# A change to a kernel

A Trainium2 kernel in raw Bass. Each change is traced through the code before it is run; then its result is given, and at the end why.

## The inputs

From the reference program:

~~~python
kernel_name = 'mk_adaln_attn_ffn_d1_seqx_r8_65ba74'
~~~

The reference program's inputs, by name, type and shape:

~~~text
x: float32 [4, 256, 256]
fside_BxSxS_0: float32 [4, 256, 256]
cond_512: float32 [4, 64]
L0_cond_w: float32 [256]
L0_cond_u: float32 [256]
L0_attn_Wq: float32 [256, 2048]
L0_attn_Wk: float32 [256, 512]
L0_attn_Wv: float32 [256, 512]
L0_attn_Wg: float32 [2048, 4]
L0_attn_Wd: float32 [512, 4]
L0_attn_Wo: float32 [2048, 256]
L0_cond2_w: float32 [256]
L0_cond2_u: float32 [256]
L0_ffn_gate_weight: float32 [64, 256]
L0_ffn_gate_up_weights: float32 [64, 256, 192]
L0_ffn_down_weights: float32 [64, 96, 256]
~~~

## The kernel

This version passes the check below. Parts that the changes do not touch are left out, as marked.

~~~python
from contextlib import ExitStack
import numpy as np
import concourse.bass as bass
from concourse import mybir
ALU = mybir.AluOpType
ACT = mybir.ActivationFunctionType
AX = mybir.AxisListType
F32 = mybir.dt.float32
F32R = mybir.dt.float32r
U32 = mybir.dt.uint32
I32 = mybir.dt.int32
SP_ENGINE = mybir.EngineType.SP
PE_ENGINE = mybir.EngineType.PE
ACT_ENGINE = mybir.EngineType.Activation
DVE_ENGINE = mybir.EngineType.DVE
P = 128
KIB = 1024
SLAB = 219 * KIB + 512
BIG = float(2.0 ** 100)
FLT_MIN = float(np.finfo(np.float32).tiny)
FLT_BIG = 3.0e38
EXP_CAP = 30.0
SIG_CAP = 88.0
BANK = 512
def adaln_attn_ffn(nc, x_t, side_t, cond, wu_t, wq_l, wk_l, wv_l, wq_t, wv_t, wgd_l, wo_l, gw_t, experts, out):
    _, NB, CC, T = side_t.shape
    C = CC * P
    NT = NB * T
    NTB = NT // P
    TB = T // P
    HD = P
    H = wq_l.shape[2] // HD
    KV = wk_l.shape[2] // HD
    G = H // KV
    NE = gw_t.shape[2]
    EW = experts.shape[2]
    I2 = (EW - C) // CC
    I = I2 // 2
    TD = cond.shape[1]
    TOPK = 8
    SCALE = float(HD) ** -0.5
    NU = NB * KV
    RW = C + 4
    CAP = NT
    HALF = NT // 2
    R = P // 2
    MORE = P
    NMORE = CAP // R - 1
    NROW = 10
    NCOPY = 4
    LOADS = 16
    PER = NE // LOADS
    NOUT = 6
    NPAIR = NT * TOPK
    assert C == 256 and T == 256 and G == 4 and NTB == 8 and TOPK == 8
    assert NE + (NT * TOPK - NE) // R <= NE + MORE and NE % (2 * LOADS) == 0
    bias_d = nc.dram_tensor("bias_rows", [NB, KV, T], F32, kind="Internal").ap()
    empty_d = nc.dram_tensor("empty_rows", [NB, KV, T], F32, kind="Internal").ap()
    slot_d = nc.dram_tensor("slot_rows", [NE * CAP, RW], F32, kind="Internal").ap()
    pair_d = nc.dram_tensor("pair_rows", [NPAIR, C], F32, kind="Internal").ap()
    with ExitStack() as ctx:
        slab_base = [0]
        slab = ctx.enter_context(nc.sbuf_tensor("slab", [P, SLAB // 4], F32))
        base = nc.sbuf_base - SLAB
        def at(name, shape, off, dt=F32):
            return nc.alloc_sbuf_tensor_at(name, shape, dt, offset=base + off)
        def sem(name):
            return ctx.enter_context(nc.semaphore(name))
        ps = ctx.enter_context(nc.psum_tensor("ps", [P, 8, BANK], F32))
        o = 0
        def take(n):
            nonlocal o
            r = o
            o += n
            return r
# ... lines 76 to 81 left out
        def tiny(name, shape):
            n = int(np.prod(shape[1:])) * 4
            t = at(name, shape, so[0])
            so[0] += (n + 31) // 32 * 32
            assert so[0] <= small + 2 * KIB + 256
            return t
# ... lines 88 to 130 left out
        eukv = at("eukv", [P, CC, T], take(2 * KIB))
        nf = at("nf", [P, CC, T], take(2 * KIB))
        df = at("df", [P, CC, T], take(2 * KIB))
# ... lines 134 to 181 left out
        before = at("before", [P, 3, NE], row_off)
# ... lines 183 to 208 left out
        xrow = [at(f"xrow{i}", [P, RW], take(row_size) if i < 3 else (i - 3) * row_size) for i in range(NROW)]
# ... lines 210 to 235 left out
        cond_sum = sem("cond_sum")
# ... lines 237 to 253 left out
        tri_zero, consts_ready, pad_set, ids_set = sem("tri_zero"), sem("consts_ready"), sem("pad_set"), sem("ids_set")
        h2_turned, x2_turned, rows_x, x2_copied = (sem(n) for n in ("h2_turned", "x2_turned", "rows_x", "x2_copied"))
        pos_done, rows_w, counted, cols_ready, cols_turned, rows_ready = (
            sem(n) for n in ("pos_done", "rows_w", "counted", "cols_ready", "cols_turned", "rows_ready"))
        sent = [sem("sent0"), sem("sent1")]
        last_sent = [sem(f"last_sent{j}") for j in range(TOPK)]
        cols_read = sem("cols_read")
        key_made = sem("key_made")
        wts_ld = [sem(f"wts_ld{i}") for i in range(LOADS)]
        rows_ld = [sem(f"rows_ld{i}") for i in range(NROW)]
        gu_copied, dn_copied = sem("gu_copied"), sem("dn_copied")
        xt_done, xt_copied, gu_done, silu_done, act_ready, at_done, at_copied, dn_done, out_copied, dest_ready = (
# ... lines 266 to 270 left out
        def round_projs(u):
            b, n = divmod(u, KV)
            r = [("Q", u + 2, i) for i in range(2)] if u + 2 < NU else []
            if b + 1 < NB:
                r += ([("G", b + 1, 0), ("V", b + 1, 0)], [("B", b + 1, 0), ("V", b + 1, 1)], [("K", b + 1, 0)], [("K", b + 1, 1)])[n]
            return r
# ... lines 277 to 279 left out
        for j in first_projs + [j for u in range(NU) for j in round_projs(u)]:
            order[j] = len(order)
        jobs = [(0, 0), (0, 1), (0, 2), (1, 0), (0, 3), (1, 1), (1, 2), (1, 3)]
        job_no = {j: i for i, j in enumerate(jobs)}
        PARTS = 5
        round_jobs = [(c, b, part) for c, b in jobs[2:] for part in range(PARTS)]
        def round_parts(u):
            return round_jobs[2 * u:2 * u + 1], round_jobs[2 * u + 1:2 * u + 2]
        routed_from = (4, 9, 12)
        block_round = (6, 7, 11, 12, 13, 14)
        def routed(u, step):
            return [b for b, r in enumerate(routed_from) if r + step == u]
        QUICK = NB - 2
        quick_block = lambda t: t // TB == QUICK
        def routed_quick(u, step):
            return [b for b in routed(u, step) if b == QUICK]
        def routed_slow(u, step):
            return [b for b in routed(u, step) if b != QUICK]
        def sent_in(u):
            return [t for t, r in enumerate(block_round) if r == u]
        turned_bank = (5, 6, 4)
        turn_bank = lambda t: 4 if t == NTB - 1 else 3
        sent_ahead = lambda t: 16 * TOPK * (t // 2)
        LAST = (NTB - 2, NTB - 1)
        row_buf = lambda t: 2 if t == NTB - 1 else t % 2
        last_bank = (2, 5)
        HELD = NE - TOPK
        FIXED, EXTRA = NE // 2, MORE // 2
        SEQ = list(range(HELD // 2)) + list(range(FIXED, FIXED + EXTRA)) + list(range(HELD // 2, FIXED))
        NDBL = len(SEQ)
        pair_ld = [[wts_ld[2 * r + h] for h in range(2)] for r in range(TOPK)]
        wts_landing = 16 * (PER // 2)
        pair_landing = wts_landing + 16
        GROUPS = [[d] for d in range(TOPK // 2)] + [[d, d + 1] for d in range(TOPK // 2, NDBL, 2)]
        NG = len(GROUPS)
        group_of = {d: g for g, ds in enumerate(GROUPS) for d in ds}
        FIRST_EXTRA = SEQ.index(FIXED)
        LAST_EXTRA = FIRST_EXTRA + EXTRA - 1
        ROUNDS = [[g] for g in range(TOPK // 2)] + [[g, g + 1] for g in range(TOPK // 2, NG, 2)]
        NR = len(ROUNDS)
        TABLE_AT = 5
        IDLE = (5, 2, 3, 2)
        AHEAD = 8
        late_two = free_scored + 7
        def two_kept(i):
            return wts[:, 2 * i * EW:2 * (i + 1) * EW].rearrange("p (e n) -> p e n", e=2)
        def two_experts(i):
            return experts[2 * i:2 * i + 2].rearrange("e p n -> p e n")
        def out_rows(d):
            return eout_first[:, d] if d < 3 else eout[:, d % NOUT]
        block = ctx.enter_context(nc.Block())
        HB = NTB // 2
        @block.sync
        def _(sp):
            by_batch = lambda a, b: a[:, :, b * T:(b + 1) * T]
            sp.dma_start(by_batch(vT, 0), side_t[:, 0]).then_inc(ld_side[0], 16)
            sp.dma_start(wu[:], wu_t).then_inc(ld_wu, 16)
            sp.dma_start(cond_b[:], cond.rearrange("(o b) d -> o (b d)", o=1).to_broadcast([P, NB * TD])).then_inc(ld_cond, 16)
            sp.dma_start(wgd_sb[:], wgd_l).then_inc(ld_wgd, 16)
            for i in range(KV):
                sp.dma_start(wT[:, i * G:(i + 1) * G], wq_t[:, i * G:(i + 1) * G]).then_inc(ld_wtq[i], 16)
            sp.dma_start(wvT[:], wv_t).then_inc(ld_wvt, 16)
            sp.dma_start(xT[:], x_t).then_inc(ld_x, 16)
            sp.dma_start(wq_raw[:], wq_l).then_inc(ld_wq, 16)
            sp.dma_start(wk[:], wk_l).then_inc(ld_wk, 16)
            sp.dma_start(wv[:], wv_l).then_inc(ld_wv, 16)
            sp.dma_start(by_batch(vT, 1), side_t[:, 1]).then_inc(ld_side[1], 16)
            for b in range(2, NB):
                sp.dma_start(by_batch(vT, b), side_t[:, b]).then_inc(ld_side[b], 16)
            sp.dma_start(gwT[:], gw_t).then_inc(ld_gw, 16)
            sp.dma_start(wo_sb[:], wo_l).then_inc(ld_wo, 16)
            for b in range(NB):
# ... lines 352 to 367 left out
                if b == 0:
                    sp.wait_ge(zeroed, 1)
                    first_rows = slot_d.rearrange("(e r) c -> r e c", e=NE)[0:R]
                    sp.dma_start(first_rows, zero[0:R].unsqueeze(1).to_broadcast([R, NE, RW])).then_inc(zeroed, 16)
            def load_two(i):
                sp.dma_start(two_kept(i), two_experts(i)).then_inc(wts_ld[2 * i // PER], 16)
            def load_rows(d, first):
                if d >= NROW:
                    sp.wait_ge(dest_ready, group_of[d - NROW] + 1)
                for h in range(2):
                    sp.dma_start(xrow[d % NROW][h * R:(h + 1) * R], slot_d[first[h], :]).then_inc(rows_ld[d % NROW], 16)
            sp.wait_ge(proj_done, len(order))
            for i in range(free_projected):
                load_two(i)
            sp.wait_ge(scores, 3 * NU)
            for i in range(free_projected, free_scored):
                load_two(i)
            sp.wait_ge(h2_full, NB)
            sp.wait_ge(out_done, NB + TB)
            for i in range(free_scored, late_two):
                load_two(i)
            for i in range(2):
                sp.wait_ge(sent[i], sent_ahead(LAST[i]))
            base_of = {}
            for d in range(NDBL):
                if d < TOPK // 2:
                    sp.wait_ge(last_sent[2 * d], 16 * len(LAST))
                    sp.wait_ge(last_sent[2 * d + 1], 16 * len(LAST))
                if d == 3:
                    sp.wait_ge(x2_turned, NTB // 2)
                j = SEQ[d]
                if j < FIXED:
                    load_rows(d, [slice((2 * j + h) * CAP, (2 * j + h) * CAP + R) for h in range(2)])
                else:
                    m = j - FIXED
                    if m == 0:
                        sp.wait_ge(rows_ready, 1)
                    if m % AHEAD == 0:
                        _, r16 = nc.values_load_multi_w_load_instructions(
                            t_rows[0:1, 2 * m:2 * (m + AHEAD)], engines=[SP_ENGINE], min_val=0, max_val=NE * CAP - R,
                            skip_runtime_bounds_check_because="each is 0 or an expert's base plus at most its row count less one tile")
                        for k in range(AHEAD):
                            base_of[m + k] = r16[2 * k:2 * k + 2]
                    load_rows(d, [bass.ds(r, R) for r in base_of[m]])
            sp.wait_ge(dn_done, group_of[LAST_EXTRA] + 1)
            for r in range(TOPK):
                last = NDBL - TOPK // 2 + r // 2
                if r % 2 == 0:
                    for i in range(NOUT) if r == 0 else [last % NOUT]:
                        sp.wait_ge(scattered[i], 16 * len(range(i, last + 1, NOUT)))
                k = TOPK - 1 - r
                for h in range(2):
                    sp.dma_start(pairs[r][:, h * HB:(h + 1) * HB],
                                 pair_d[k * NT:(k + 1) * NT].rearrange("(p b) c -> p b c", p=P)[:, h * HB:(h + 1) * HB]
                                 ).then_inc(pair_ld[r][h], 16)
            out_t = out.rearrange("b (j p) c -> p (b j) c", p=P)
            sp.wait_ge(y_ready, 1)
            sp.dma_start(out_t[:, 0:HB], x2tm[:, 0:HB]).then_inc(stored, 16)
            for i in range(2):
                sp.wait_ge(y_copied, i + 1)
                sp.dma_start(out_t[:, HB + 2 * i:HB + 2 * i + 2], pairs[0][:, HB + 2 * i:HB + 2 * i + 2]).then_inc(stored, 16)
            sp.wait_ge(stored, 48)
        @block.gpsimd
        def _(pool):
            nc.gpsimd.memset(ident[:], 0.0).then_inc(ident_ready, 1)
            pool.wait_ge(ident_ready, 1)
            nc.gpsimd.affine_select(out=ident[:], in_=ident[:], compare_op=ALU.not_equal, fill=1.0, base=0,
                                    pattern=[[-1, P]], channel_multiplier=1).then_inc(ident_ready, 1)
            for t_, b_, m_ in ((iota_p, 0, 1), (dump_p, NPAIR, 0), (tile_no, 1, 1)):
                nc.gpsimd.iota(t_[:], pattern=[[0, 1]], base=b_, channel_multiplier=m_, allow_small_or_imprecise_dtypes=True)
            def f32(a):
                return a.bitcast(F32)
            def cond_products(job):
                n = job_no[job]
                b = job[1]
                pool.wait_ge(cond_exp, n + 1)
                nc.gpsimd.tensor_tensor(eukv[:], euk[:], vT[:, :, b * T:(b + 1) * T], ALU.mult).then_inc(cond_uv, 1)
            def cond_sums(job):
                n = job_no[job]
                pool.wait_ge(cond_scan, n + 1)
                pool.wait_ge(cond_uv, n + 1)
                nc.gpsimd.tensor_tensor(df[:], df[:], euk[:], ALU.add).then_inc(cond_sum, 1)
                nc.gpsimd.tensor_tensor(nf[:], nf[:], eukv[:], ALU.add).then_inc(cond_sum, 1)
            def masks(b):
                pool.wait_ge(bm_loaded[b % 2], 32 * (b // 2 + 1))
                for m in (bm0[b % 2][:], bm1[b % 2][:, :, P:T]):
                    nc.gpsimd.affine_select(out=m, in_=m, compare_op=ALU.is_ge, fill=BIG, base=0,
                                            pattern=[[0, KV], [-1, P]], channel_multiplier=1).then_inc(bm_ready, 1)
            def number_rows(t):
                r = rows[t % 2]
                if sent_ahead(t):
                    pool.wait_ge(sent[t % 2], sent_ahead(t))
                nc.gpsimd.iota(r[:, :, C + 1], pattern=[[NT, TOPK]], base=t, channel_multiplier=NTB,
                               allow_small_or_imprecise_dtypes=True).then_inc(ids_set, 1)
                pool.wait_ge(ids_set, t + 1)
                pool.wait_ge(rows_x, t + 1)
            def number_last_rows(t):
                r = rows[row_buf(t)]
                if t == LAST[1]:
                    pool.wait_ge(pt_done, 3 * NU)
                    nc.gpsimd.memset(r[:, :, C:RW], 0.0).then_inc(pad_set, 1)
                    pool.wait_ge(pad_set, 3)
                else:
                    pool.wait_ge(sent[t % 2], sent_ahead(t))
                nc.gpsimd.iota(r[:, :, C + 1], pattern=[[NT, TOPK]], base=t, channel_multiplier=NTB,
                               allow_small_or_imprecise_dtypes=True).then_inc(ids_set, 1)
            def send_rows(t, picks):
                r = rows[t % 2]
                for k in picks:
                    pool.wait_ge(rows_w, t * TOPK + k + 1)
                    nc.gpsimd.indirect_dma_start(
                        out=slot_d, out_offset=bass.IndirectOffsetOnAxis(ap=pair_slot[:, t, k:k + 1], axis=0),
                        in_=r[:, k, :], in_offset=None).then_inc(sent[t % 2], 16)
            def wq_low(n):
                pool.wait_ge(wq_hi, n + 1)
                w = slice(n * G * HD, (n + 1) * G * HD)
                nc.gpsimd.tensor_tensor(wql[:, :, w], wq_raw[:, :, w], f32(wqh[:, :, w]), ALU.subtract).then_inc(wq_lo, 1)
            pool.wait_ge(cond_scan, 1)
            cond_products((0, 0))
            pool.wait_ge(cond_uv, 1)
            nc.gpsimd.tensor_tensor(nf[:], nf[:], eukv[:], ALU.add).then_inc(cond_sum, 2)
            wq_low(0)
            pool.wait_ge(bias_ready, 1)
# ... lines 491 to 495 left out
            wq_low(3)
            nc.gpsimd.memset(zero[:], 0.0).then_inc(zeroed, 1)
            for u in range(NU):
                b, n = divmod(u, KV)
# ... lines 500 to 511 left out
                if u == KV:
                    pool.wait_ge(x_added, 1)
                    nc.gpsimd.memset(tri[:], 0.0).then_inc(tri_zero, 1)
                    pool.wait_ge(tri_zero, 1)
                    nc.gpsimd.affine_select(out=tri[:], in_=tri[:], compare_op=ALU.is_ge, fill=1.0, base=0,
                                            pattern=[[-1, P]], channel_multiplier=1)
                    nc.gpsimd.memset(ones[:], 1.0)
                    nc.gpsimd.memset(before[:, 0, :], 0.0)
                    nc.gpsimd.iota(i_off[:], pattern=[[R, NMORE]], base=R, channel_multiplier=0, allow_small_or_imprecise_dtypes=True)
                    nc.gpsimd.iota(ei_row[:], pattern=[[CAP, NE], [R, NMORE]], base=0, channel_multiplier=0,
                                   allow_small_or_imprecise_dtypes=True)
                    nc.gpsimd.iota(ei_off[:], pattern=[[EW, NE], [0, NMORE]], base=0, channel_multiplier=0,
                                   allow_small_or_imprecise_dtypes=True)
                    nc.gpsimd.iota(e_base[:], pattern=[[CAP, NE]], base=0, channel_multiplier=0,
                                   allow_small_or_imprecise_dtypes=True).then_inc(consts_ready, 1)
                    pool.wait_ge(zeroed, 17)
                    for r in rows[:2]:
                        nc.gpsimd.memset(r[:, :, C:RW], 0.0).then_inc(pad_set, 1)
                    pool.wait_ge(pad_set, 2)
                for t in sent_in(u):
# ... lines 532 to 538 left out
            number_last_rows(LAST[0])
            pool.wait_ge(ids_set, NTB)
            for j in range(TOPK):
                k = TOPK - 1 - j
                for i, t in enumerate(LAST):
                    pool.wait_ge(rows_x, t + 1)
                    pool.wait_ge(rows_w, TOPK * LAST[0] + 2 * j + i + 1)
                    nc.gpsimd.indirect_dma_start(
                        out=slot_d, out_offset=bass.IndirectOffsetOnAxis(ap=pair_slot[:, t, k:k + 1], axis=0),
                        in_=rows[row_buf(t)][:, k, :], in_offset=None).then_inc(last_sent[j], 16)
            for d in range(NDBL):
                pool.wait_ge(out_copied, group_of[d] + 1)
# ... lines 551 to 556 left out
        def _(act):
            seq = [0]
            def link(ins):
                seq[0] += 1
                ins.then_inc(act_seq, 1)
                act.wait_ge(act_seq, seq[0])
# ... lines 563 to 592 left out
            def cond_exps(job):
                act.wait_ge(cond_in, job_no[job] + 1)
                nc.scalar.activation(ek[:], ek[:], ACT.Exp)
                nc.scalar.activation(euk[:], euk[:], ACT.Exp).then_inc(cond_exp, 1)
            def h_hi_part(b):
                act.wait_ge(h_full, b + 1)
                copy(hh[:, b % 2], hf[:, b % 2]).then_inc(h_hi, 1)
            def normalise(u):
                act.wait_ge(recips, u + 1)
                for lg, c in ((lg0, 0), (lg1, G)):
                    for h in range(G):
                        t = lg[u % 2][:, h, :]
                        ins = copy(t, t, rinv[:, u % 2, c + h:c + h + 1])
                    ins.then_inc(norms, 1)
            def softmax_exp(u):
                for i in range(3):
                    act.wait_ge(logits, 3 * u + i + 1)
                    heads = range(G) if i == 0 else range(2 * (i - 1), 2 * i)
                    for h in heads:
                        t = (lg0 if i == 0 else lg1)[u % 2][:, h, :]
                        c = h if i == 0 else G + h
                        ins = nc.scalar.activation(t, t, ACT.Exp, bias=mneg[:, u % 2, c:c + 1], scale=-1.0,
                                                   accum_out=rsum[:, u % 2, c:c + 1])
                    ins.then_inc(exps, 1)
            def load_table(func, i):
                nc.scalar.activation(scrap[:, i:i + 1], tf[:, 0:1], func)
            def route_sig(b):
                act.wait_ge(x_added, b + 1)
                act.wait_ge(cond_uv, job_no[(1, b)] + 1)
                act.wait_ge(cond_scan, job_no[(1, b)] + 1)
                s_ = slice(b * T, (b + 1) * T)
                nc.scalar.activation(vT[:, :, s_], xT[:, :, s_], ACT.Sigmoid).then_inc(sig2_ready, 1)
            def sig_block(i):
                act.wait_ge(x_added, NB + i)
                act.wait_ge(cond_uv, job_no[(1, NB - 1)] + 1)
                act.wait_ge(cond_scan, job_no[(1, NB - 1)] + 1)
                s_ = slice(LAST[i] * P, (LAST[i] + 1) * P)
                nc.scalar.activation(vT[:, :, s_], xT[:, :, s_], ACT.Sigmoid).then_inc(sig2_ready, 1)
            def route_exp(b):
                act.wait_ge(rt_shift, b + (TB if b == NB - 1 else 1))
                nc.scalar.activation(rl[:], rl[:], ACT.Exp).then_inc(rt_exp, 1)
            def fill_rows(t):
                act.wait_ge(pad_set, 2)
                act.wait_ge(h2_turned, t + 1)
                if t == LAST[1]:
                    act.wait_ge(pt_done, 3 * NU)
                elif sent_ahead(t):
                    act.wait_ge(sent[t % 2], sent_ahead(t))
                copy(rows[row_buf(t)][:, :, 0:C], ps[:, turn_bank(t), 0:C].unsqueeze(1).to_broadcast([P, TOPK, C])).then_inc(rows_x, 1)
# ... lines 642 to 652 left out
            def wq_high(n):
                act.wait_ge(ld_wq, 16)
                w = slice(n * G * HD, (n + 1) * G * HD)
                copy(wqh[:, :, w], wq_raw[:, :, w]).then_inc(wq_hi, 1)
# ... lines 657 to 729 left out
            route_exp(NB - 1)
            for t in LAST:
                fill_rows(t)
            load_table(ACT.Silu, 2)
            def copy_turned(a):
                n = len(GROUPS[a])
                act.wait_ge(at_done, a + 1)
                if a >= 2:
                    act.wait_ge(dn_done, a - 1)
                copy(aT[a % 2][0:I, 0:n, :], ps[0:I, 4 + a % 2, 0:n * P].rearrange("p (k t) -> p k t", k=n)).then_inc(at_copied, 1)
            def silu(u):
                n = len(GROUPS[u])
                act.wait_ge(gu_done, u + 1)
                if u >= 1:
                    act.wait_ge(act_ready, u)
                nc.scalar.activation(sact[:, 0:n, :], ps[:, 2 + u % 2, 0:n * I2].rearrange("p (k i) -> p k i", k=n)[:, :, 0:I],
                                     ACT.Silu).then_inc(silu_done, 1)
            def copy_out(a):
                d, n = GROUPS[a][0], len(GROUPS[a])
                act.wait_ge(dn_done, a + 1)
                act.wait_ge(dest_ready, a + 1)
                for x in GROUPS[a]:
                    if x >= NOUT:
                        act.wait_ge(scattered[x % NOUT], 16 * (x // NOUT))
                if n == 1:
                    copy(out_rows(d), ps[:, 6 + a % 2, 0:C]).then_inc(out_copied, 1)
                else:
                    copy(eout[:, d % NOUT:d % NOUT + n, :], ps[:, 6 + a % 2, 0:n * C].rearrange("p (k c) -> p k c", k=n)
                         ).then_inc(out_copied, 1)
            def load_two(i):
                if i == free_kept:
                    act.wait_ge(rows_ready, 1)
                nc.scalar.dma_start(two_kept(i), two_experts(i)).then_inc(wts_ld[2 * i // PER], 16)
            dn_off = {}
            def copy_down(g):
                for d in GROUPS[g]:
                    m = SEQ[d] - FIXED
                    if m < 0:
                        continue
                    if m == 0:
                        act.wait_ge(rows_ready, 1)
                        for i in range(LOADS):
                            act.wait_ge(wts_ld[i], wts_landing)
                        for i in range(3):
                            act.wait_ge(scattered[i], 16)
                    if m % AHEAD == 0:
                        _, o8 = nc.values_load_multi_w_load_instructions(
                            t_off[0:1, 1, m:m + AHEAD], engines=[ACT_ENGINE], min_val=0, max_val=(NE - 1) * EW,
                            skip_runtime_bounds_check_because="each is 0 or an expert's number times the width of its weights")
                        for k in range(AHEAD):
                            dn_off[m + k] = o8[k]
                    if m >= NCOPY:
                        act.wait_ge(dn_done, group_of[FIRST_EXTRA + m - NCOPY] + 1)
                    copy(copy_dn[m % NCOPY][0:I], wts[0:I, bass.ds(dn_off[m] + CC * I2, C)]).then_inc(dn_copied, 1)
            for k in range(NTB // 2):
                act.wait_ge(x2_turned, k + 1)
                copy(x2tm[:, 2 * k:2 * k + 2, :], ps[:, 6 + k % 2, :].rearrange("p (t c) -> p t c", t=2)).then_inc(x2_copied, 1)
            next_two = late_two
            for g in range(NR + 2):
                us = ROUNDS[g - 1] if 1 <= g <= NR else []
                outs = ROUNDS[g - 2] if g >= 2 else []
                for a in outs:
                    copy_turned(a)
                for u in us:
                    silu(u)
                for a in outs:
                    copy_out(a)
                for u in us:
                    copy_down(u)
                if g == 2:
                    act.wait_ge(last_sent[TOPK - 1], 16 * len(LAST))
                    for i in range(next_two, next_two + 3):
                        load_two(i)
                    next_two += 3
                elif g > 2:
                    for i in range(next_two, min(next_two + len(outs), FIXED)):
                        load_two(i)
                        next_two += 1
            for i in range(2):
                act.wait_ge(pe_folded, i + 1)
                copy(pairs[0][:, HB + 2 * i:HB + 2 * i + 2], ps[:, i, :].rearrange("p (b c) -> p b c", b=2)).then_inc(y_copied, 1)
        @block.vector
        def _(dve):
            seq = [0]
            def link(ins):
                seq[0] += 1
                ins.then_inc(dve_seq, 1)
                dve.wait_ge(dve_seq, seq[0])
            V = nc.vector
            f32 = lambda a: a.bitcast(F32)
            def cond_part(c, b, part):
                n = job_no[(c, b)]
                v = vT[:, :, b * T:(b + 1) * T]
                d = lambda cc: decay[:, c, cc, b:b + 1]
                if part == 0:
                    dve.wait_ge(ld_side[b], 16)
                    V.tensor_scalar(ek[:], v, EXP_CAP, None, ALU.min)
                    for cc in range(CC):
                        ucol = wu[:, 4 * c + 2 + cc:4 * c + 3 + cc]
                        ins = V.tensor_scalar(euk[:, cc, :], v[:, cc, :], ucol, EXP_CAP, ALU.add, ALU.min)
                    ins.then_inc(cond_in, 1)
                elif part == 1:
                    dve.wait_ge(cond_exp, n + 1)
                    link(V.tensor_tensor(ekv[:], ek[:], v, ALU.mult))
                    for cc in range(CC):
                        dd = d(cc).to_broadcast([P, T])
                        V.tensor_tensor_scan(out=nf[:, cc, :], data0=dd, data1=ekv[:, cc, :], initial=0.0, op0=ALU.mult, op1=ALU.add)
                        ins = V.tensor_tensor_scan(out=df[:, cc, :], data0=dd, data1=ek[:, cc, :], initial=0.0, op0=ALU.mult, op1=ALU.add)
                    link(ins)
                elif part == 2:
                    for cc in range(CC):
                        ins = scan_back(c, b, cc)
                    join_scans(c, b, ins)
                elif part == 3:
                    dve.wait_ge(cond_sum, 2 * n + 1)
                    link(V.tensor_scalar(df[:], df[:], 1e-8, None, ALU.max))
                    link(V.reciprocal(df[:], df[:]))
                else:
                    dve.wait_ge(cond_sum, 2 * (n + 1))
                    if c == 0:
                        link(V.scalar_tensor_tensor(out=nf[:], in0=nf[:], scalar=ofac[:, b:b + 1], in1=df[:], op0=ALU.mult, op1=ALU.mult))
                        dve.wait_ge(sig_ready, b + 1)
                        V.tensor_tensor(hf[:, b % 2], nf[:], sig[:, :, b * T:(b + 1) * T], ALU.mult).then_inc(h_full, 1)
                    else:
                        link(V.scalar_tensor_tensor(out=sig[:, :, b * T:(b + 1) * T], in0=nf[:], scalar=ofac[:, b:b + 1], in1=df[:], op0=ALU.mult, op1=ALU.mult))
            def rev(a):
                return a[:, ::-1]
            def scan_back(c, b, cc):
                dd = decay[:, c, cc, b:b + 1].to_broadcast([P, T])
                V.tensor_tensor_scan(out=rev(nb_[:, cc, 0:T]), data0=dd, data1=rev(ekv[:, cc, :]), initial=0.0, op0=ALU.mult, op1=ALU.add)
                return V.tensor_tensor_scan(out=rev(db_[:, cc, 0:T]), data0=dd, data1=rev(ek[:, cc, :]), initial=0.0, op0=ALU.mult, op1=ALU.add)
            def join_scans(c, b, scanned):
                link(scanned)
                for cc in range(CC):
                    dd = decay[:, c, cc, b:b + 1]
                    V.scalar_tensor_tensor(out=nf[:, cc, :], in0=nb_[:, cc, 1:T + 1], scalar=dd, in1=nf[:, cc, :], op0=ALU.mult, op1=ALU.add)
                    ins = V.scalar_tensor_tensor(out=df[:, cc, :], in0=db_[:, cc, 1:T + 1], scalar=dd, in1=df[:, cc, :], op0=ALU.mult, op1=ALU.add)
                ins.then_inc(cond_scan, 1)
            def h_lo_part(b):
                dve.wait_ge(h_hi, b + 1)
                V.tensor_tensor(hl[:, b % 2], hf[:, b % 2], f32(hh[:, b % 2]), ALU.subtract).then_inc(h_lo, 1)
            def proj_lo_part(j):
# ... lines 872 to 875 left out
                if kind == "Q":
                    s_ = slice(2 * h, 2 * h + 2)
                    V.scalar_tensor_tensor(out=ql[:, s_, :], in0=p.rearrange("p (m t) -> p m t", m=2)[:, :, P:T], scalar=-SCALE,
                                           in1=f32(qh[:, s_, :]), op0=ALU.mult, op1=ALU.subtract).then_inc(proj_lo, 1)
                elif kind == "K":
                    s_ = slice(2 * h, 2 * h + 2)
                    V.tensor_tensor(kl[:, s_, :], p.rearrange("p (m t) -> p m t", m=2), f32(kh[:, s_, :]),
                                    ALU.subtract).then_inc(proj_lo, 1)
                elif kind == "V":
                    if h == 0:
                        V.tensor_copy(vf[i % 2][:, h, BANK // 2:BANK], p[:, BANK // 2:BANK]).then_inc(proj_lo, 1)
                    else:
                        V.tensor_tensor(vl1[i % 2][:], p, f32(vh1[i % 2][:]), ALU.subtract).then_inc(proj_lo, 1)
                elif kind == "G":
                    V.tensor_scalar(ge[:], gd[:, :, 0:KV], -1.0, SIG_CAP, ALU.mult, ALU.min).then_inc(proj_lo, 1)
                    dve.wait_ge(gate_exp, i + 1)
                    link(V.tensor_scalar(gs[:], gs[:], 1.0, None, ALU.add))
# ... lines 893 to 899 left out
                else:
                    V.tensor_tensor_scan(out=bscan[:], data0=brow[:], data1=brow[:], initial=FLT_BIG, op0=ALU.min,
                                         op1=ALU.min).then_inc(proj_lo, 1)
                    dve.wait_ge(proj_lo, k + 1)
                    if i > 0:
# ... lines 905 to 919 left out
            def row_sums(u):
                dve.wait_ge(exps, 3 * u + 3)
                link(V.scalar_tensor_tensor(out=rsum[:, u % 2, 0:G], in0=mneg[:, u % 2, 0:G], scalar=float(T - P) / BIG,
                                            in1=rsum[:, u % 2, 0:G], op0=ALU.mult, op1=ALU.add))
                V.reciprocal(rinv[:, u % 2, :], rsum[:, u % 2, :]).then_inc(recips, 1)
            wide = lambda a: a.unsqueeze(2).to_broadcast([P, TB, NE])
            route_ps = ps[:, 2, 0:TB * NE].rearrange("p (t e) -> p t e", t=TB)
            def route_h(b):
                dve.wait_ge(sig2_ready, b + 1)
                s_ = slice(b * T, (b + 1) * T)
                V.tensor_tensor(vT[:, :, s_], vT[:, :, s_], sig[:, :, s_], ALU.mult).then_inc(h2_full, 1)
            def route_shift(b):
                dve.wait_ge(rt_logits, b + 1)
                link(V.tensor_reduce(rmx[:], route_ps, AX.X, ALU.max))
                V.tensor_tensor(rl[:], route_ps, wide(rmx[:]), ALU.subtract).then_inc(rt_shift, 1)
# ... lines 935 to 952 left out
            def route_key(b):
                dve.wait_ge(pos_done, b + 1)
                V.scalar_tensor_tensor(out=key[:], in0=route_ps, scalar=1.0, in1=e_base[:].unsqueeze(1).to_broadcast([P, TB, NE]),
                                       op0=ALU.add, op1=ALU.add).then_inc(key_made, 1)
                dve.wait_ge(key_made, b + 1)
                link(V.tensor_tensor(key[:], key[:], picked[:], ALU.mult))
            def route_slots(b):
                for t in range(TB):
                    ins = V.max(ktop[:, TB * b + t, :], key[:, t, :])
                link(ins)
                hs = slice(TB * b, TB * (b + 1))
                link(V.tensor_scalar(pair_slot[:, hs], ktop[:, hs], -1.0, None, ALU.add))
            def route_rows(n):
                t = n % TB
                if n:
                    dve.wait_ge(rows_w, TOPK * n)
                dve.wait_ge(pad_set, 2)
                if sent_ahead(n):
                    dve.wait_ge(sent[n % 2], sent_ahead(n))
                for k in range(TOPK):
                    V.scalar_tensor_tensor(out=hit[:, k, :], in0=key[:, t, :], scalar=ktop[:, n, k:k + 1], in1=rcomb[:, t, :],
                                           op0=ALU.is_equal, op1=ALU.mult, accum_out=rows[n % 2][:, k, C:C + 1]).then_inc(rows_w, 1)
# ... lines 975 to 996 left out
            link(V.tensor_tensor(df[:], df[:], euk[:], ALU.add))
            V.tensor_scalar(df[:], df[:], 1e-8, None, ALU.max).then_inc(cond_scan, 1)
            dve.wait_ge(cond_scan, 1)
            link(V.reciprocal(df[:], df[:]))
# ... lines 1001 to 1085 left out
            def add_block(i):
                dve.wait_ge(out_done, NB + i + 1)
                xs = xT[:, :, last_cols(i)]
                V.tensor_tensor(xs, ps[:, i, 0:CC * P].rearrange("p (m t) -> p m t", m=CC), xs, ALU.add).then_inc(x_added, 1)
            def h2_block(i):
                dve.wait_ge(sig2_ready, NB + i)
                s_ = last_cols(i)
                V.tensor_tensor(vT[:, :, s_], vT[:, :, s_], sig[:, :, s_], ALU.mult).then_inc(h2_full, 1)
            def shift_block(i):
                dve.wait_ge(rt_logits, NB + i)
                link(V.tensor_reduce(rmx[:, i:i + 1], last_ps(i), AX.X, ALU.max))
                V.tensor_scalar(rl[:, i, :], last_ps(i), rmx[:, i:i + 1], None, ALU.subtract).then_inc(rt_shift, 1)
            def slots_block(i):
                dve.wait_ge(pos_done, NB + i)
                V.scalar_tensor_tensor(out=key[:, i, :], in0=last_ps(i), scalar=1.0, in1=e_base[:], op0=ALU.add,
                                       op1=ALU.add).then_inc(key_made, 1)
                dve.wait_ge(key_made, NB + i)
                link(V.tensor_tensor(key[:, i, :], key[:, i, :], picked[:, i, :], ALU.mult))
                link(V.max(ktop[:, LAST[i], :], key[:, i, :]))
                link(V.tensor_scalar(pair_slot[:, LAST[i], :], ktop[:, LAST[i], :], -1.0, None, ALU.add))
            def last_hit(m):
                j, i = divmod(m, len(LAST))
                k, n = TOPK - 1 - j, LAST[i]
                if m >= TOPK:
                    dve.wait_ge(rows_w, TOPK * LAST[0] + m - TOPK + 1)
                V.scalar_tensor_tensor(out=hit[:, m % TOPK, :], in0=key[:, i, :], scalar=ktop[:, n, k:k + 1], in1=rcomb[:, i, :],
                                       op0=ALU.is_equal, op1=ALU.mult, accum_out=rows[row_buf(n)][:, k, C:C + 1]).then_inc(rows_w, 1)
# ... lines 1113 to 1118 left out
            route_pick(NB - 1)
            dve.wait_ge(rows_w, TOPK * LAST[0])
            dve.wait_ge(sent[LAST[0] % 2], sent_ahead(LAST[0]))
            slots_block(0)
            last_hit(0)
# ... lines 1124 to 1167 left out
            def copy_turned_rows(g):
                n = len(GROUPS[g])
                dve.wait_ge(xt_done, g + 1)
                if g >= len(xg):
                    dve.wait_ge(gu_done, g - len(xg) + 1)
                V.tensor_copy(xg[g % len(xg)][:, 0:n].rearrange("p k a t -> p (k a t)"), ps[:, g % 2, 0:n * C]).then_inc(xt_copied, 1)
            def find_rows(g):
                if GROUPS[g][0] == FIRST_EXTRA:
                    dve.wait_ge(cols_read, 2)
                for d in GROUPS[g]:
                    j = SEQ[d]
                    V.tensor_copy(wcol[:, d:d + 1], xrow[d % NROW][:, C:C + 1])
                    ins = V.scalar_tensor_tensor(out=dest[:, d:d + 1], in0=xrow[d % NROW][:, C + 1:C + 2], scalar=valid[:, j:j + 1],
                                                 in1=to_dump[:, j:j + 1], op0=ALU.mult, op1=ALU.add)
                ins.then_inc(dest_ready, 1)
            def weigh(u):
                dve.wait_ge(silu_done, u + 1)
                if u >= 2:
                    dve.wait_ge(at_done, u - 1)
                for k, d in enumerate(GROUPS[u]):
                    ins = V.scalar_tensor_tensor(out=aact[u % 2][:, k, :], in0=sact[:, k, :], scalar=wcol[:, d:d + 1],
                                                 in1=ps[:, 2 + u % 2, k * I2 + I:(k + 1) * I2], op0=ALU.mult, op1=ALU.mult)
                ins.then_inc(act_ready, 1)
# ... lines 1191 to 1238 left out
        def _(pe):
            def mm3(o_, a, b_, start, stop):
                nc.tensor.matmul(o_, a[0], b_[0], start=start, stop=False)
                nc.tensor.matmul(o_, a[0], b_[1], start=False, stop=False)
                return nc.tensor.matmul(o_, a[1], b_[0], start=False, stop=stop)
            T_ = lambda o_, i_, n=P: nc.tensor.transpose(o_, i_, ident[0:n, 0:n])
# ... lines 1245 to 1325 left out
            def turn_probs(u):
                for i in range(3):
                    pe.wait_ge(norms, 2 * u + (1 if i == 0 else 2))
                    if i == 2:
                        pe.wait_ge(logits, 3 * min(u + 2, NU))
                    elif u:
                        pe.wait_ge(ot_copied, 2 * (u - 1) + i + 1)
                    for h in range(G):
                        src = lg0[u % 2][:, h, :] if i == 0 else lg1[u % 2][:, h, (i - 1) * P:i * P]
                        ins = T_(ps[:, turned_bank[i], h * P:(h + 1) * P], src)
                    ins.then_inc(pt_done, 1)
# ... lines 1337 to 1365 left out
            def project_last(i):
                pe.wait_ge(ot_copied, 2 * (NU - 1) + i + 1)
                pe.wait_ge(proj_lo, len(order))
                for m in range(CC):
                    for h in range(G):
                        ins = nc.tensor.matmul(ps[:, i, m * P:(m + 1) * P], wo_sb[:, (KV - 1) * G + h, m * P:(m + 1) * P],
                                               oT[:, h, i * P:(i + 1) * P], start=(m == 0 and h == 0), stop=(m == CC - 1 and h == G - 1))
                ins.then_inc(out_done, 1)
            def logits_block(i):
                pe.wait_ge(h2_full, NB + i)
                pe.wait_ge(key_made, NB - 1)
                pe.wait_ge(logits, 3 * NU)
                for cc in range(CC):
                    ins = nc.tensor.matmul(ps[:, last_bank[i], 0:NE], vT[:, cc, LAST[i] * P:(LAST[i] + 1) * P], gwT[:, cc, :],
                                           start=(cc == 0), stop=(cc == CC - 1))
                ins.then_inc(rt_logits, 1)
            def positions_block(i):
                pe.wait_ge(rt_shift, NB + i)
                pe.wait_ge(rt_pick, LAST[i] + 1)
                o_ = ps[:, last_bank[i], 0:NE]
                nc.tensor.matmul(o_, tri[:], picked[:, i, :], start=True, stop=False)
                nc.tensor.matmul(o_, ones[:], before[:, LAST[i] % 3, :], start=False, stop=True).then_inc(pos_done, 1)
            def route_logits(b, u):
                if b == 0:
                    pe.wait_ge(ld_gw, 16)
                else:
                    pe.wait_ge(key_made, b)
                pe.wait_ge(h2_full, b + 1)
                pe.wait_ge(logits, 3 * min(u + 1, NU - 1) + 1)
                for t in range(TB):
                    for cc in range(CC):
                        ins = nc.tensor.matmul(ps[:, 2, t * NE:(t + 1) * NE], vT[:, cc, b * T + t * P:b * T + (t + 1) * P], gwT[:, cc, :],
                                               start=(cc == 0), stop=(cc == CC - 1))
                ins.then_inc(rt_logits, 1)
            def route_positions(b, u):
                pe.wait_ge(consts_ready, 1)
                pe.wait_ge(rt_pick, TB * (b + 1))
                pe.wait_ge(logits, 3 * min(u + 1, NU - 1) + 1)
                for t in range(TB):
                    o_ = ps[:, 2, t * NE:(t + 1) * NE]
                    nc.tensor.matmul(o_, tri[:], picked[:, t, :], start=True, stop=False)
                    ins = nc.tensor.matmul(o_, ones[:], before[:, (TB * b + t) % 3, :], start=False, stop=True)
                ins.then_inc(pos_done, 1)
            def turn_block(t, u):
                pe.wait_ge(logits, 3 * min(u + 1, NU - 1) + turn_bank(t) - 1)
                if t:
                    pe.wait_ge(rows_x, t if turn_bank(t) == 3 else t - 1)
                for cc in range(CC):
                    ins = T_(ps[:, turn_bank(t), cc * P:(cc + 1) * P], vT[:, cc, t * P:(t + 1) * P])
                ins.then_inc(h2_turned, 1)
# ... lines 1416 to 1449 left out
            def turn_tokens(src, k, done):
                for t in range(2):
                    for cc in range(CC):
                        ins = T_(ps[:, 6 + k % 2, (t * CC + cc) * P:(t * CC + cc + 1) * P],
                                 src[:, cc, (2 * k + t) * P:(2 * k + t + 1) * P])
                ins.then_inc(done, 1)
# ... lines 1456 to 1460 left out
            for i in range(TB):
                positions_block(i)
            nc.tensor.matmul(ps[:, 0, 0:NE], ones[:], before[:, NTB % 3, :], start=True, stop=True).then_inc(counted, 1)
            for k in range(4):
                if k >= 2:
                    pe.wait_ge(x2_copied, k - 1)
                turn_tokens(xT, k, x2_turned)
            pe.wait_ge(cols_read, 1)
            pe.wait_ge(x2_copied, NTB // 2)
            off_of = {}
            def turn_rows(g):
                if g >= 2:
                    pe.wait_ge(xt_copied, g - 1)
                for k, d in enumerate(GROUPS[g]):
                    pe.wait_ge(rows_ld[d % NROW], 32 * (d // NROW + 1))
                    for cc in range(CC):
                        ins = T_(ps[:, g % 2, (k * CC + cc) * P:(k * CC + cc + 1) * P], xrow[d % NROW][:, cc * P:(cc + 1) * P])
                ins.then_inc(xt_done, 1)
            def turn_act(a):
                pe.wait_ge(act_ready, a + 1)
                if a >= 2:
                    pe.wait_ge(at_copied, a - 1)
                if a == TABLE_AT:
                    pe.wait_ge(cols_read, 2)
                for k in range(len(GROUPS[a])):
                    ins = T_(ps[0:I, 4 + a % 2, k * P:(k + 1) * P], aact[a % 2][:, k, :])
                ins.then_inc(at_done, 1)
# ... lines 1488 to 1542 left out
            def keep_clock(n):
                for _ in range(n):
                    nc.tensor.matmul(ps[:, 5, :], ident[:], x2tm[:, 0:2, :].rearrange("p t c -> p (t c)"), start=True, stop=True)
# ... lines 1546 to 1572 left out
_INS = ['x_t', 'side_t', 'cond_512', 'wu_t', 'wq_l', 'wk_l', 'wv_l', 'wq_t', 'wv_t', 'wgd_l', 'wo_l', 'gw_t', 'experts']
_OUTS = [((4, 256, 256), 'float32')]
# ... lines 1575 to 1591 left out
def kernel(**inputs):
# ... lines 1593 to 1605 left out
    for name in _INS:
        a = _np.ascontiguousarray(inputs[name])
        arrays[f"in_{name}_dram"] = a
        args.append(nc.dram_tensor(f"in_{name}_dram", a.shape, _mybir.dt.from_np(a.dtype), kind="ExternalInput").ap())
    for i, (shape, dtype) in enumerate(_OUTS):
        dt = _mybir.dt.from_np(_np.dtype(dtype))
        args.append(nc.dram_tensor(f"out_{i}_dram", shape, dt, kind="ExternalOutput").ap())
# ... lines 1613 to 1616 left out
~~~

## The check

Each version is built for the chip and then run in the instruction-level simulator with its race detector on. The run must end, and the outputs must be finite and agree with the reference within bounds. A version can fail by a data race, a semaphore race, a deadlock, NaN or inf, wrong values, a read of memory that it has not written, or a refusal by the build. The simulator fills memory that was never written with NaN and refuses most reads of bytes that still belong to an earlier tile.

## Change 1, to the kernel above

~~~diff
--- before.py
+++ after.py
@@ -448,6 +448,7 @@
                 pool.wait_ge(cond_uv, n + 1)
                 nc.gpsimd.tensor_tensor(df[:], df[:], euk[:], ALU.add).then_inc(cond_sum, 1)
                 nc.gpsimd.tensor_tensor(nf[:], nf[:], eukv[:], ALU.add).then_inc(cond_sum, 1)
+                nc.gpsimd.tensor_tensor(eukv[:], nf[:], df[:], ALU.pow)
             def masks(b):
                 pool.wait_ge(bm_loaded[b % 2], 32 * (b // 2 + 1))
                 for m in (bm0[b % 2][:], bm1[b % 2][:, :, P:T]):
~~~

### Trace

1. The single hunk adds `nc.gpsimd.tensor_tensor(eukv[:], nf[:], df[:], ALU.pow)` at the end of `cond_sums`, on the Pool queue. It reads `nf` and `df` and writes `eukv`, all SBUF `[P, CC, T]` F32, with `CC` 2 and `T` 256. It carries no increment and adds no wait. No PSUM bank, tag or index changes.

2. Operands. All three buffers are SBUF tiles with the same shape, and `eukv`, `nf` and `df` each take 2 KiB from `take(2 * KIB)`. GpSimd therefore touches no PSUM, and space is unchanged. Is `ALU.pow` accepted for a Pool tensor-tensor? The Trainium skill does not say, and no printed line uses it. A refusal cannot be derived from the page.

3. Pool's own queue around the new line. For job n, `cond_products` writes `eukv` and increments `cond_uv`. `cond_sums` then waits `cond_scan` n+1 and `cond_uv` n+1. Its first add writes `df` and increments `cond_sum`; its second writes `nf` and increments `cond_sum`. The new instruction immediately reads both results. Does anything wait between? There is no `pool.wait_ge(cond_sum, ...)`. The kernel elsewhere waits between dependent Pool operations: `memset(ident)`, `pool.wait_ge(ident_ready, 1)`, then `affine_select`; also `tri_zero` before `tri`.

4. Could core ownership excuse that missing wait? The Trainium skill's GPSIMD page states that core k serves partitions 16k to 16k+15, and that the hazard occurs when an instruction reads partitions another core wrote. Here the partitions match, so each core reads its own output. That weakens the same-queue suspicion on silicon, although completion of the earlier instruction is still not waited for. The finding should not rest on this pair alone.

5. Semaphore values for DVE. The inline path for job (0,0) increments `cond_sum` by 2. Job (0,1) is number 1: its `df` add raises the count to 3 and its `nf` add raises it to 4. DVE part 3 waits `cond_sum >= 2 * 1 + 1 = 3`, then executes `V.tensor_scalar(df[:], df[:], 1e-8, None, ALU.max)` and `V.reciprocal(df[:], df[:])`. Both write `df` in place. Value 3 arrives before the `nf` add has finished, and therefore before the new instruction has finished reading `df`.

6. Does any later wait close the pair? Part 4 waits `cond_sum >= 4`, which is the increment on the `nf` add, still ahead of the new instruction. It writes `nf` in place when c is 0: `out=nf[:], in0=nf[:]`. Pool still reads `nf` and `df` with nothing signalled. The DVE `link` calls use `dve_seq` and order only DVE. So for job 1 both `df` and `nf` have a Pool read beside a DVE write with no ordering edge.

7. Middle and last jobs. Job (1,1) is number 5: part 3 waits 11 and part 4 waits 12, again the increments of the two adds. Part 4 with c 1 writes `sig`, leaving only the `df` overlap there. For the last number, 7, the printed DVE lines near the end handle `df` themselves with `V.tensor_tensor(df[:], df[:], euk[:], ALU.add)`, so that job may bypass `cond_sums`. The calls inside the Pool round loop are left out, but the function has the printed job interface, and rounds cover the jobs in `jobs[2:]` as well as (0,1) outside them.

8. Next use of `eukv`. The following `cond_products` waits only `cond_exp`, then overwrites `eukv` on the same queue. Its `cond_uv` increment belongs to its own product. The new value is consumed by no printed instruction, so outputs would not change if timing were benign. The old reader of `eukv` is the `nf` add just ahead, another unwaited same-queue pair.

9. Values. `nf` is a sum of exponentials multiplied by `v`, so it can be negative, while `df` is generally non-integral. A real power of such a pair can be NaN. This lands in scratch `eukv`, which the next product overwrites. It is a second possible fault, dependent on whether intermediate NaN is reported.

10. Hang check. The added instruction waits for nothing and increments nothing, so every semaphore total remains unchanged. No new cycle arises.

11. Weighing. The unordered `df` pair exists on every printed-line reading: DVE is released by the first add's increment while a later Pool instruction still reads `df`. The `nf` pair is similar for c 0. The race detector should report this access conflict. NaN in scratch and refusal of `pow` on Pool rank behind it, since neither is settled by the code. The forecast is a data race on `df` or `nf`.

Verdict before the run: it fails with a data race (chance of passing: 4 in 100).

### Result

The version failed with a data race.

~~~text
RaceCondition: Single-core race (core 0)
READ(nf_91) without proper synchronization with prior op WRITE(nf_91) which is Pool instruction #20, but this READ is only synchronized with Pool instructions through #17.
Prior Instruction I-1422 :  PL TensorTensor out=[dt.float32@nf_91_set:[[512, 128], [1, 512]]] in=[dt.float32@nf_91_set:[[512, 128], [1, 512]], dt.float32@eukv_90_set:[[512, 128], [1, 512]]] op=AluOpType.add  update:S[cond_sum]++1
Current Instruction I-1423 :  PL TensorTensor out=[dt.float32@eukv_90_set:[[512, 128], [1, 512]]] in=[dt.float32@nf_91_set:[[512, 128], [1, 512]], dt.float32@df_92_set:[[512, 128], [1, 512]]] op=AluOpType.pow 
~~~

## Trying a fix

Step 3 found this: Prior I-1422, Pool #20, is the `nf` add; Current I-1423 is the `pow`, synchronized only through #17. Step 4 wrongly discounted it. The repair must also hold DVE back, as steps 5 and 6 require.

~~~diff
--- before.py
+++ after.py
@@ -235,4 +235,5 @@
         cond_scan = sem("cond_scan")
         cond_sum = sem("cond_sum")
+        pow_in = sem("pow_in")
         h_full, h_hi, h_lo = sem("h_full"), sem("h_hi"), sem("h_lo")
         proj_done, proj_hi, proj_lo = sem("proj_done"), sem("proj_hi"), sem("proj_lo")
@@ -443,11 +444,14 @@
                 pool.wait_ge(cond_exp, n + 1)
                 nc.gpsimd.tensor_tensor(eukv[:], euk[:], vT[:, :, b * T:(b + 1) * T], ALU.mult).then_inc(cond_uv, 1)
+            pow_jobs = [0]
             def cond_sums(job):
                 n = job_no[job]
                 pool.wait_ge(cond_scan, n + 1)
                 pool.wait_ge(cond_uv, n + 1)
-                nc.gpsimd.tensor_tensor(df[:], df[:], euk[:], ALU.add).then_inc(cond_sum, 1)
-                nc.gpsimd.tensor_tensor(nf[:], nf[:], eukv[:], ALU.add).then_inc(cond_sum, 1)
-                nc.gpsimd.tensor_tensor(eukv[:], nf[:], df[:], ALU.pow)
+                nc.gpsimd.tensor_tensor(df[:], df[:], euk[:], ALU.add).then_inc(pow_in, 1)
+                nc.gpsimd.tensor_tensor(nf[:], nf[:], eukv[:], ALU.add).then_inc(pow_in, 1)
+                pow_jobs[0] += 1
+                pool.wait_ge(pow_in, 2 * pow_jobs[0])
+                nc.gpsimd.tensor_tensor(eukv[:], nf[:], df[:], ALU.pow).then_inc(cond_sum, 2)
             def masks(b):
                 pool.wait_ge(bm_loaded[b % 2], 32 * (b // 2 + 1))
~~~

Waiting for both adds on `pow_in` orders the `pow` after its inputs. Raising `cond_sum` by 2 on the `pow` keeps the total per job and releases DVE parts 3 and 4 only after the reads; the next product likely follows through `cond_exp`. One semaphore is added. Remaining risks are NaN from a negative `nf` in scratch `eukv`, and left-out code that uses `eukv`. A pass is more likely than not. Chance of passing: 77 in 100.

The patched version passed the check.

The run confirms the wait on `pow_in` and accepts the `pow`; it was not run on a chip. The patch cures the fault and keeps the change. Moving `cond_sum` to the `pow` follows from the code, but no run tested it alone; it gives up the overlap of DVE part 3 with the `nf` add. That the next product comes after the `pow` by way of `cond_exp` rests on calls that are left out; the passing run reported no race there.

## Why change 1 failed

The deciding rule comes from the message: queue position on Pool does not order a read after a write without a wait. In the passing kernel the two adds stand alone. Neither reads what the other writes, and DVE waits for `cond_sum` before using their results.

Harm on a chip is not shown: each core reads its own share, and no printed line consumes the value.

The trace in hindsight. The outcome was reached mainly by another cause. Step 3 found the reported pair, but step 4 set it aside ("The finding should not rest on this pair alone") and step 11 ranked the DVE overlap first. Step 4's core argument agrees with the Trainium skill's GPSIMD page, which ties the hazard to partitions that a different core wrote, but the checker does not grant it.

Step 7 is false in "the printed DVE lines near the end handle `df` themselves" for number 7. Those lines wait for `cond_scan` 1 and pair with Pool's inline `cond_products((0, 0))`: that is job 0, not job 7. Its account of the round calls rested on left-out lines.

The runs settle step 2: the build accepted `pow` on Pool. The DVE overlap of steps 5 and 6 was not reported; the patched version closes it. It keeps the `pow` and passes, so the possible NaN of step 9 did not fail the check; whether one arose in `eukv` is not shown.

To carry over. When an instruction is added behind another on the Pool queue and reads its output, look for a wait between them that follows the producer's completion, directly or through another engine; an increment that only another engine waits for, with no wait back on Pool, does not satisfy this checker.
